# A change to a kernel

A Trainium2 kernel in Tile for eight cores. Each change is traced through the code before it is run; then its result is given, and at the end why.

## The inputs

From the reference program:

~~~python
kernel_name = 'mk_sandwich_d1_jaxref_r4_a0256f'
_drawn_inputs = setup_float32
def setup_float32(seed: int=0):
    np.random.seed(seed)
    _w = jnp.asarray
    def _L0_attn_setup():
        import jax, jax.numpy as jnp
        import numpy as np
        B, T, HID = (16, 128, 256)
        NH, NKV, D = (8, 4, 128)
        THETA = 10000.0
        def _rotate_half(x):
            x1, x2 = (x[..., :x.shape[-1] // 2], x[..., x.shape[-1] // 2:])
            return jnp.concatenate((-x2, x1), axis=-1)
        key = jax.random.key(0)
        k0, k1, k2, k3, k4 = jax.random.split(key, 5)
        s = 0.02
        return {'hidden_states': jax.random.normal(k0, (B, T, HID), dtype=jnp.float32), 'Wq': s * jax.random.normal(k1, (HID, NH * D), dtype=jnp.float32), 'Wk': s * jax.random.normal(k2, (HID, NKV * D), dtype=jnp.float32), 'Wv': s * jax.random.normal(k3, (HID, NKV * D), dtype=jnp.float32), 'Wo': s * jax.random.normal(k4, (NH * D, HID), dtype=jnp.float32)}
    _L0_attn_in = _L0_attn_setup()
    def _L0_ffn_setup():
        import jax, jax.numpy as jnp
        import numpy as np
        N_EXPERTS = 8
        TOP_K = 2
        D_MODEL = 256
        HIDDEN = 1024
        ROUTED_H = 256
        BATCH, SEQ = (2, 1024)
        key = jax.random.key(0)
        ks = jax.random.split(key, 8)
        std = 0.02
        return {'x': jax.random.normal(ks[0], (BATCH, SEQ, D_MODEL), dtype=jnp.float32), 'w12': std * jax.random.normal(ks[1], (N_EXPERTS, 2 * ROUTED_H, D_MODEL), dtype=jnp.float32), 'w3': std * jax.random.normal(ks[2], (N_EXPERTS, D_MODEL, ROUTED_H), dtype=jnp.float32), 'shared_w1': std * jax.random.normal(ks[3], (HIDDEN, D_MODEL), dtype=jnp.float32), 'shared_w2': std * jax.random.normal(ks[4], (HIDDEN, D_MODEL), dtype=jnp.float32), 'shared_w3': std * jax.random.normal(ks[5], (D_MODEL, HIDDEN), dtype=jnp.float32), 'router_w': std * jax.random.normal(ks[6], (N_EXPERTS, D_MODEL), dtype=jnp.float32), 'expert_bias': jnp.zeros((N_EXPERTS,), dtype=jnp.float32)}
    _L0_ffn_in = _L0_ffn_setup()
    _d = {'L0_attn_hidden_states': _L0_attn_in['hidden_states'], 'L0_attn_Wq': _L0_attn_in['Wq'], 'L0_attn_Wk': _L0_attn_in['Wk'], 'L0_attn_Wv': _L0_attn_in['Wv'], 'L0_attn_Wo': _L0_attn_in['Wo'], 'L0_ffn_w12': _L0_ffn_in['w12'], 'L0_ffn_w3': _L0_ffn_in['w3'], 'L0_ffn_shared_w1': _L0_ffn_in['shared_w1'], 'L0_ffn_shared_w2': _L0_ffn_in['shared_w2'], 'L0_ffn_shared_w3': _L0_ffn_in['shared_w3'], 'L0_ffn_router_w': _L0_ffn_in['router_w'], 'L0_ffn_expert_bias': _L0_ffn_in['expert_bias']}
    _x0 = _d['L0_attn_hidden_states']
    _d['L0_attn_hidden_states'] = jax.random.normal(jax.random.fold_in(jax.random.key(0), 1), (16, 512, 256), dtype=_x0.dtype)
    del _x0
    return _d
def setup_float32(seed=0):
    import zlib
    import numpy as np
    out = dict(_drawn_inputs(seed))
    spreads = {'L0_ffn_expert_bias': (0.0, 0.1)}
    factors = {}
    for name, (base, spread) in spreads.items():
        noise = np.random.default_rng([zlib.crc32(name.encode()), seed]).standard_normal(out[name].shape)
        drawn = base * np.exp(spread * noise) if base else spread * noise
        out[name] = jnp.asarray(drawn.astype(out[name].dtype))
    for name, factor in factors.items():
        out[name] = (out[name] * factor).astype(out[name].dtype)
    return out
def setup_inputs():
    return {k: jnp.asarray(v).astype(jnp.bfloat16) for k, v in setup_float32(0).items()}
~~~

## The kernel

This version passes the check below. Parts that the changes do not touch are left out, as marked.

~~~python
from contextlib import ExitStack
import numpy as np
import ml_dtypes
import concourse.bass as bass
from concourse import mybir
from concourse.libnrt import PhysicalAddress, logical_to_physical_core_id
from concourse.replica_groups import get_dma_mask_from_physical
BF = mybir.dt.bfloat16
F = mybir.dt.float32
I32 = mybir.dt.int32
U32 = mybir.dt.uint32
ALU = mybir.AluOpType
ACT = mybir.ActivationFunctionType
ET = mybir.EngineType
AX = mybir.AxisListType
EPS = 1e-5
NH, NKV, T, HID, E = 8, 4, 512, 256, 8
SCALE = 1.0 / float(np.sqrt(128.0))
# ... lines 19 to 24 left out
def rope_tables():
    d = np.arange(64, dtype=np.float64) * 2.0 / 128.0
    inv = 1.0 / 10000.0**d
    ang = np.outer(inv, np.arange(T, dtype=np.float64))
# ... lines 29 to 35 left out
def kernel(tc, ins, outs):
# ... lines 37 to 44 left out
    rx = nc.dram_tensor("rx", [7, 8, 128, 256], BF)
    es = ExitStack()
    with es:
        W = es.enter_context(tc.sbuf_pool(name="w", bufs=1))
        A = es.enter_context(tc.sbuf_pool(name="act", bufs=1))
        P = es.enter_context(tc.psum_pool(name="ps", bufs=1))
        att = ExitStack()
        Q = att.enter_context(tc.sbuf_pool(name="att", bufs=2))
        M = es.enter_context(tc.sbuf_pool(name="tmp", bufs=2, side="right"))
        def big(dt=F, n=1024):
            return P.tile([128, n], dt, name="big", tag="big", bufs=2)
        def sm(dt=F, n=512):
            return P.tile([128, n], dt, name="sm", tag="sm", bufs=4)
        es.enter_context(tc.manual_schedule(engines={ET.SP, ET.PE, ET.Pool, ET.DVE, ET.Activation}))
        xs = A.tile([128, 8, 256], BF, name="xs")
# ... lines 60 to 64 left out
        cs = W.tile([128, 2, T], BF, name="cs")
        wo = W.tile([128, 8, 256], BF, name="wo")
# ... lines 67 to 69 left out
        nc.sync.dma_start(out=xs[:, 0:2, :], in_=xv[:, 0:2, :])
        nc.scalar.dma_start(out=xs[:, 2:4, :], in_=xv[:, 2:4, :])
        nc.sync.dma_start(out=wk[:], in_=ins["L0_attn_Wk"][:, :].rearrange("(k p) n -> p k n", p=128))
        nc.scalar.dma_start(out=cst[:], in_=c_d[:, :])
        nc.sync.dma_start(out=xs[:, 4:8, :], in_=xv[:, 4:8, :])
# ... lines 75 to 79 left out
        ident, upper, ones = cst[:, 0:128], cst[:, 128:256], cst[:, 256:384]
        cosT, sinT = cs[:, 0, :], cs[:, 1, :]
        w1T = W.tile([128, 2, 1024], BF, name="w1T")
        w2T = W.tile([128, 2, 1024], BF, name="w2T")
# ... lines 84 to 86 left out
        neghalf = W.tile([128, 8], F, name="neghalf")
# ... lines 88 to 92 left out
        nc.vector.memset(neghalf[:], -0.5)
        nc.scalar.activation(out=warm[:], in_=epst[:, 0:1], func=ACT.Sqrt)
        pw = sm()
        for _ in range(18):
            nc.tensor.matmul(pw[:, 0:256], lhsT=zero[:, 0:128], rhs=zero[:], start=True, stop=True)
        vsb = Q.tile([128, 8, 4, 130], BF, name="vsb", bufs=1)
        nc.gpsimd.memset(vsb[:, :, :, 128:129], 1.0)
        def load_early():
            nc.sync.dma_start(out=wo[:], in_=ins["L0_attn_Wo"][:, :].rearrange("(k p) n -> p k n", p=128))
            nc.sync.dma_start_transpose(out=w1T[:], in_=ins["L0_ffn_shared_w1"][:, :])
            nc.sync.dma_start_transpose(out=w2T[:], in_=ins["L0_ffn_shared_w2"][:, :])
        def load_late():
            nc.sync.dma_start(out=rc[:], in_=rc_d[:, :])
            nc.sync.dma_start(out=biasb[:], in_=ins["L0_ffn_expert_bias"][:].rearrange("(o e) -> o e", o=1).broadcast_to([128, 8]))
            for b in range(2):
                nc.sync.dma_start(out=XS[b][:, :].rearrange("(n p) d -> p n d", p=128), in_=zero[:, None, :].broadcast_to([128, NT, 256]))
            nc.sync.dma_start_transpose(out=w3T[:], in_=ins["L0_ffn_shared_w3"][:, :])
# ... lines 110 to 127 stand in the diff
            rs = M.tile([128, 4], F, name="rs1")
            for n in range(4):
                stats(xs[:, 4 * b + n, :], mv[:, n, :])
            nc.scalar.activation(out=rs[:], in_=mv[:, :, 1], func=ACT.Sqrt, bias=epst[:, 0:1])
            nc.vector.reciprocal(out=rs[:], in_=rs[:])
            for n in range(4):
                nc.vector.tensor_scalar(out=xh[:, n, :], in0=xs[:, 4 * b + n, :], scalar1=mv[:, n, 0:1], scalar2=rs[:, n : n + 1], op0=ALU.subtract, op1=ALU.mult)
            return xh
        def ln_turn(b, xh, hh):
            pt = sm(BF, 1024)
            for n in (2 * hh, 2 * hh + 1):
                for k in range(2):
                    o = k * 256 + (n - 2 * hh) * 128
                    nc.tensor.transpose(pt[:, o : o + 128], xh[:, n, k * 128 : (k + 1) * 128], ident)
            c0 = b * 512 + hh * 256
            nc.scalar.copy(out=xT[:, :, c0 : c0 + 256], in_=pt[:, 0:512].rearrange("p (k t) -> p k t", k=2))
        turning = []
        def turn_step():
            if turning:
                turning.pop(0)()
        def qk_chunk(b, c, pool_t2):
            p = big()
            for i in range(2):
                h = 2 * c + i
# ... lines 152 to 158 stand in the diff
            nc.sync.dma_start(out=swp[0:64], in_=raw[64:128])
            nc.sync.dma_start(out=swp[64:128], in_=raw[0:64])
# ... lines 161 to 172 stand in the diff
            def pooled():
                second()
                turning.insert(1, both)
            turning.append(pooled if pool_t2 else rest)
        def v_tile(b, n):
# ... lines 178 to 184 stand in the diff
                yield
                if ci in (1, 2):
# ... lines 187 to 193 stand in the diff
        def attn(b):
            def score(g, widths, ptiles):
                p = big()
                tot = sum(w for _, w in widths)
                pt = Q.tile([128, 2, tot], BF, name=f"pt{widths[0][0]}", bufs=3)
# ... lines 199 to 205 stand in the diff
                for j, w in widths:
                    nc.gpsimd.affine_select(out=pt[:, :, off : off + 128], in_=pt[:, :, off : off + 128], pattern=[[0, 2], [1, 128]], compare_op=ALU.is_ge, fill=0.0, base=0, channel_multiplier=-1)
                    ptiles.append((pt, off))
                    off += w
            def weighted(g, i, ptiles):
                po = sm()
                for h in range(2):
# ... lines 213 to 223 stand in the diff
                yield
            for g in range(4):
                cur = []
                for w, rows in zip(PARTS, ((0, 1), (2,), (3,))):
                    if g < 3:
                        score(g + 1, w, cur)
                    for i in rows:
                        weighted(g, i, prev)
                    yield
                prev = cur
        def range_flag():
            ok = A.tile([128, 64], F, name="ok")
            okb = A.tile([128, 64], BF, name="okb")
            flat = rl[:].rearrange("p b n -> p (b n)")
            nc.vector.tensor_scalar(out=ok[:], in0=flat, scalar1=1e-20, scalar2=None, op0=ALU.is_ge)
            nc.vector.scalar_tensor_tensor(out=okb[:], in0=flat, scalar=1e30, in1=ok[:], op0=ALU.is_le, op1=ALU.mult)
            yield
            pf = sm()
            nc.tensor.matmul(pf[0:1, 0:64], lhsT=ones[:, 0:1], rhs=okb[:], start=True, stop=True)
            cnt = A.tile([1, 1], F, name="okc")
            nc.vector.tensor_reduce(out=cnt[:], in_=pf[0:1, 0:64], axis=AX.X, op=ALU.add)
            bad = flag["bad"] = A.tile([1, 1], I32, name="bad")
# ... lines 246 to 281 stand in the diff
            oTs, pas, rsa = {}, {}, {}
# ... lines 283 to 291 stand in the diff
                pa = pas[i] = sm()
                for h in range(8):
                    nc.tensor.matmul(pa[:, 0:256], lhsT=oTs[i][:, h, :], rhs=wo[:, h, :], start=(h == 0), stop=(h == 7))
                stats(pa[:, 0:256], mva[:, i, :])
                rsa[i] = rstd_of(mva[:, i, 1:2], 1, f"a{n}")
            def residual(i):
                n = 4 * b + i
                nc.vector.scalar_tensor_tensor(out=x1[:, n, :], in0=pas[i][:, 0:256], scalar=rsa[i][:], in1=xs[:, n, :], op0=ALU.mult, op1=ALU.add)
                stats(x1[:, n, :], mvb[:, i, :])
                rsb[i] = rstd_of(mvb[:, i, 1:2], 1, f"b{n}")
                nc.vector.scalar_tensor_tensor(out=nca[:, n : n + 1], in0=mva[:, i, 0:1], scalar=-1.0, in1=rsa[i][:], op0=ALU.mult, op1=ALU.mult)
            def normal(i):
                n = 4 * b + i
                nc.vector.tensor_scalar(out=xh2[:, n, :], in0=x1[:, n, :], scalar1=mvb[:, i, 0:1], scalar2=rsb[i][:], op0=ALU.subtract, op1=ALU.mult)
            def flip(i):
                n = 4 * b + i
                pt = sm(BF, 1024)
                for k in range(2):
                    nc.tensor.transpose(pt[:, k * 128 : (k + 1) * 128], xh2[:, n, k * 128 : (k + 1) * 128], ident)
                nc.scalar.copy(out=x2T[:, :, n * 128 : (n + 1) * 128], in_=pt[:, 0:256].rearrange("p (k t) -> p k t", k=2))
            fs = {"T": turn, "A": project, "B": residual, "C": normal, "F": flip}
            for slot in "T0 T1 A0 T2 A1 B0 T3 A2 B1 C0 A3 B2 C1 F0 B3 C2 F1 C3 F2 F3".split():
                fs[slot[0]](int(slot[1]))
                yield slot
        gate = A.tile([128, 8, 2], F, name="gate")
        idx = A.tile([128, 8, 2], I32, name="idx")
        eis = {}
        keep = {}
        def kept(name, b, shape, dt):
            if (name, b) not in keep:
                keep[name, b] = A.tile(shape, dt, name=f"{name}{b}")
            return keep[name, b]
        def route(b):
            pr = sm()
            for i in range(4):
                for k in range(2):
                    nc.tensor.matmul(pr[:, i * 8 : (i + 1) * 8], lhsT=x2T[:, k, (4 * b + i) * 128 : (4 * b + i + 1) * 128], rhs=rT[:, k, 0:8], start=(k == 0), stop=(k == 1))
            sc = kept("sc", b, [128, 4, 8], F)
            nc.scalar.activation(out=sc[:], in_=pr[:, 0:32].rearrange("p (i e) -> p i e", i=4), func=ACT.Tanh, scale=0.5)
            yield
            nc.vector.tensor_scalar(out=sc[:], in0=sc[:], scalar1=0.5, scalar2=0.5, op0=ALU.mult, op1=ALU.add)
            sel = M.tile([128, 4, 8], F, name="sel")
            nc.vector.tensor_tensor(out=sel[:], in0=sc[:], in1=biasb[:, None, :].broadcast_to([128, 4, 8]), op=ALU.add)
            m8 = M.tile([128, 4, 8], F, name="m8")
            mi = M.tile([128, 4, 8], U32, name="mi")
# ... lines 337 to 341 left out
            mf = M.tile([128, 4, 2], F, name="mf")
            nc.vector.tensor_copy(out=mf[:], in_=mi[:, :, 0:2])
            oh = kept("oh", b, [128, 4, 2, 8], F)
            nc.vector.tensor_tensor(out=oh[:], in0=mf[:, :, :, None].broadcast_to([128, 4, 2, 8]), in1=rc[:, None, None, 0:8].broadcast_to([128, 4, 2, 8]), op=ALU.is_equal)
            ohs = kept("ohs", b, [128, 4, 8], BF)
            nc.vector.tensor_tensor(out=ohs[:], in0=oh[:, :, 0, :], in1=oh[:, :, 1, :], op=ALU.add)
            yield
            pc = sm()
# ... lines 350 to 355 left out
            gt = M.tile([128, 8, 4], F, name="gt")
            nc.vector.tensor_tensor(out=gt[:], in0=pc[:, 32:40, None].broadcast_to([128, 8, 4]), in1=rc[:, None, 8:12].broadcast_to([128, 8, 4]), op=ALU.is_gt)
            nt = M.tile([128, 8], F, name="nt")
            nc.vector.tensor_reduce(out=nt[:], in_=gt[:], axis=AX.X, op=ALU.add)
            yield
            cm = M.tile([128, 8, 8], F, name="cm")
            nc.vector.tensor_tensor(out=cm[:], in0=nt[:, None, :].broadcast_to([128, 8, 8]), in1=rc[:, 12:76].rearrange("p (a b) -> p a b", a=8), op=ALU.mult)
            first = M.tile([128, 8], F, name="first")
            nc.vector.tensor_reduce(out=first[:], in_=cm[:], axis=AX.X, op=ALU.add)
            pm = M.tile([128, 4, 8], F, name="pm")
            nc.vector.scalar_tensor_tensor(out=pm[:], in0=first[:, None, :].broadcast_to([128, 4, 8]), scalar=128.0, in1=pc[:, 0:32].rearrange("p (i e) -> p i e", i=4), op0=ALU.mult, op1=ALU.add)
            yield
            pp = M.tile([128, 4, 2, 8], F, name="pp")
            nc.vector.tensor_tensor(out=pp[:], in0=oh[:], in1=pm[:, :, None, :].broadcast_to([128, 4, 2, 8]), op=ALU.mult)
            pf = M.tile([128, 4, 2], F, name="pf")
            nc.vector.tensor_reduce(out=pf[:], in_=pp[:], axis=AX.X, op=ALU.add)
            nc.vector.tensor_copy(out=idx[:, 4 * b : 4 * b + 4, :], in_=pf[:])
            yield
            last = M.tile([1, 8], F, name="last")
            nc.vector.tensor_tensor(out=last[:], in0=first[0:1, :], in1=nt[0:1, :], op=ALU.add)
            le = M.tile([1, 15, 8], F, name="le")
            nc.vector.tensor_tensor(out=le[:], in0=rc[0:1, 76:91, None].broadcast_to([1, 15, 8]), in1=last[:, None, :].broadcast_to([1, 15, 8]), op=ALU.is_ge)
            ef = M.tile([1, 16], F, name="ef")
            nc.vector.tensor_reduce(out=ef[:, 0:15], in_=le[:], axis=AX.X, op=ALU.add)
            ei = A.tile([1, 16], I32, name=f"ei{b}")
# ... lines 381 to 383 left out
            tg = M.tile([128, 4, 2, 8], F, name="tg")
            nc.vector.tensor_tensor(out=tg[:], in0=oh[:], in1=sc[:, :, None, :].broadcast_to([128, 4, 2, 8]), op=ALU.mult)
            nc.vector.tensor_reduce(out=gate[:, 4 * b : 4 * b + 4, :], in_=tg[:], axis=AX.X, op=ALU.add)
            yield
            sc_ins = []
            for i in range(4):
                for k in range(2):
                    n = 4 * b + i
                    d = nc.gpsimd.indirect_dma_start(out=XS[b][:, :], out_offset=bass.IndirectOffsetOnAxis(ap=idx[:, n, k : k + 1], axis=0), in_=xh2[:, n, :], in_offset=None)
# ... lines 393 to 397 left out
        hs_of = {}
        def shared_h(b):
            ts = slice(b * 512, (b + 1) * 512)
            hs = hs_of[b] = kept("hs", b, [128, 8, 512], BF)
            for j in range(8):
                p = big()
                for half in range(2):
                    for k in range(2):
                        wsrc = (w1T if half == 0 else w2T)[:, k, j * 128 : (j + 1) * 128]
                        nc.tensor.matmul(p[:, half * 512 : (half + 1) * 512], lhsT=wsrc, rhs=x2T[:, k, ts], start=(k == 0), stop=(k == 1))
                s = M.tile([128, 512], BF, name="silu", bufs=3)
                nc.scalar.activation(out=s[:], in_=p[:, 0:512], func=ACT.Silu)
                nc.vector.tensor_tensor(out=hs[:, j, :], in0=s[:], in1=p[:, 512:1024], op=ALU.mult)
                yield
        def shared_y(b, i, stop):
            py = sm()
            for j in range(8):
                nc.tensor.matmul(py[:, 0:256], lhsT=hs_of[b][:, j, i * 128 : (i + 1) * 128], rhs=w3T[:, j, :], start=(j == 0), stop=stop and j == 7)
            return py
        def sparse_load(b):
            xg = C.tile([128, 2, NT * 128], BF, name=f"xg{b}", bufs=1)
# ... lines 419 to 421 left out
        def sparse(b, xg):
            ev = {}
            def load_ids(u):
                if u < len(pairs):
                    t0, w = pairs[u]
                    _, vals = nc.values_load_multi_w_load_instructions(eis[b][0:1, t0 : t0 + w], engines=[ET.PE], min_val=0, max_val=7, skip_runtime_bounds_check_because="a count of experts clamped to 7")
# ... lines 428 to 430 left out
            def up(u):
                t0, w = pairs[u]
                p = big()
                for q in range(w):
                    t = t0 + q
                    for k in range(2):
                        nc.tensor.matmul(p[:, q * 512 : (q + 1) * 512], lhsT=xg[:, k, t * 128 : (t + 1) * 128], rhs=weT[:, bass.ds(ev[t], 1), k * 512 : (k + 1) * 512].rearrange("p o m -> p (o m)"), start=(k == 0), stop=(k == 1))
                pv = p[:].rearrange("p (q m) -> p q m", q=2)
                s = M.tile([128, 2, 256], BF, name="silu", bufs=3)
                nc.scalar.activation(out=s[:, 0:w, :], in_=pv[:, 0:w, 0:256], func=ACT.Silu)
                hps[u] = C.tile([128, 2, 256], BF, name="hp", bufs=3)
                nc.vector.tensor_tensor(out=hps[u][:, 0:w, :], in0=s[:, 0:w, :], in1=pv[:, 0:w, 256:512], op=ALU.mult)
            def flip(u):
                w = pairs[u][1]
                pt = sm(BF, 1024)
                for q in range(w):
                    for k in range(2):
                        nc.tensor.transpose(pt[:, (2 * q + k) * 128 : (2 * q + k + 1) * 128], hps[u][:, q, k * 128 : (k + 1) * 128], ident)
                hTs[u] = C.tile([128, 4, 128], BF, name="hT", bufs=3)
                nc.vector.tensor_copy(out=hTs[u][:, 0 : 2 * w, :], in_=pt[:, 0 : 256 * w].rearrange("p (a t) -> p a t", t=128))
            def down(u):
                t0, w = pairs[u]
                py = sm()
                for q in range(w):
                    for k in range(2):
                        nc.tensor.matmul(py[:, q * 256 : (q + 1) * 256], lhsT=hTs[u][:, 2 * q + k, :], rhs=weT[:, bass.ds(ev[t0 + q], 1), 1024 + k * 256 : 1024 + (k + 1) * 256].rearrange("p o m -> p (o m)"), start=(k == 0), stop=(k == 1))
                ys = C.tile([128, 2, 256], BF, name="ys", bufs=3)
                nc.scalar.copy(out=ys[:, 0:w, :], in_=py[:, 0 : 256 * w].rearrange("p (q d) -> p q d", d=256))
# ... lines 459 to 471 left out
        def gather(b, i):
            yg = C.tile([128, 2, 256], BF, name="yg", bufs=4)
            for k in range(2):
                n = 4 * b + i
                nc.gpsimd.indirect_dma_start(out=yg[:, k, :], out_offset=None, in_=YS[b][:, :], in_offset=bass.IndirectOffsetOnAxis(ap=idx[:, n, k : k + 1], axis=0))
            return yg
        mvy = A.tile([128, 8, 2], F, name="mvy")
        rsy = {}
        def gate_diag(n):
            dg = C.tile([128, 2, 128], BF, name="dg", bufs=4)
            for k in range(2):
                nc.vector.tensor_scalar(out=dg[:, k, :], in0=ident, scalar1=gate[:, n, k : k + 1], scalar2=None, op0=ALU.mult)
            return dg
        def add_routed(n, py, dg, yg, tail, held=None):
            if held is not None:
                nc.tensor.matmul(py[:, 0:256], lhsT=ident, rhs=held, start=True, stop=False)
            for k in range(2):
                nc.tensor.matmul(py[:, 0:256], lhsT=dg[:, k, :], rhs=yg[:, k, :], start=False, stop=(k == 1))
            stats(py[:, 0:256], mvy[:, n, :])
            if tail:
                rsy[n] = A.tile([128, 1], F, name=f"rsy{n}")
                nc.scalar.activation(out=rsy[n][:], in_=mvy[:, n, 1:2], func=ACT.Sqrt, bias=epst[:, 0:1])
                nc.vector.reciprocal(out=rsy[n][:], in_=rsy[n][:])
            else:
                rsy[n] = rstd_of(mvy[:, n, 1:2], 1, f"y{n}")
        def finish(n, py):
            acc = C.tile([128, 256], F, name="acc")
            cb = M.tile([128, 1], F, name="cb")
            nc.vector.scalar_tensor_tensor(out=acc[:], in0=py[:, 0:256], scalar=rsy[n][:], in1=x1[:, n, :], op0=ALU.mult, op1=ALU.add)
            nc.vector.scalar_tensor_tensor(out=cb[:], in0=mvy[:, n, 0:1], scalar=rsy[n][:], in1=nca[:, n : n + 1], op0=ALU.mult, op1=ALU.subtract, reverse1=True)
            nc.scalar.activation(out=osend[:, n, :], in_=acc[:], func=ACT.Identity, bias=cb[:])
        def step(gen, count=1):
            for _ in range(count):
                next(gen, None)
        def drain(gen):
            for _ in gen:
                pass
# ... lines 509 to 519 stand in the diff
        ln_turn(1, xh_1, 1)
        step(q0, 2)
        for _ in range(4):
            turn_step()
            step(q0)
        for _ in range(10):
            turn_step()
            step(q1)
        load_early()
        a0 = attn(0)
        for t in range(15):
            turn_step()
            step(a0)
        while turning:
            turn_step()
        load_late()
        prt = sm(BF, 1024)
        for k in range(2):
            nc.tensor.transpose(prt[:, k * 16 : k * 16 + 8], rw[:, k * 128 : (k + 1) * 128], ident[0:8, 0:8])
        nc.vector.tensor_copy(out=rT[:, :, 0:8], in_=prt[:, 0:32].rearrange("p (k e) -> p k e", k=2)[:, :, 0:8])
        a1, p0, r0 = attn(1), post(0), route(0)
# ... lines 541 to 567 stand in the diff
            py = shared_y(0, y0[0], True)
            nc.scalar.copy(out=ysh[:, y0[0], :], in_=py[:, 0:256])
            y0[0] += 1
        for what in plan.split():
            if what == "y":
                held_y()
            else:
                step({"p": p1, "r": r0, "s": r0, "t": r1, "h": h0}[what])
        drain(h0)
        drain(p1)
        drain(r0)
# ... lines 579 to 619 stand in the diff
                                osend[:, a:z, :],
                                remote_sem=cc.sems[pi],
                                pid=dst.pnc,
# ... lines 623 to 638 stand in the diff
                pys[i] = shared_y(1, i, False)
                add_routed(4 + i, pys[i], dgs[i], yg1[i], True)
                if i:
                    finish(3 + i, pys[i - 1])
                if i == 2:
# ... lines 644 to 647 stand in the diff
~~~

## The check

Each version is built for the chip and then run in the instruction-level simulator with its race detector on. The run must end, and the outputs must be finite and agree with the reference within bounds. A version can fail by a data race, a semaphore race, a deadlock, NaN or inf, wrong values, a read of memory that it has not written, or a refusal by the build. The simulator fills memory that was never written with NaN and refuses most reads of bytes that still belong to an earlier tile. Tile gives a tile its slot at its first write; tiles of one tag take their slots in the order in which the code first writes them, while other ready work may be reordered; a deadlock over slots is found when the kernel is built.

## Change 1, to the kernel above

~~~diff
--- before.py
+++ after.py
@@ -110,18 +110,20 @@
             for e in range(8):
                 nc.sync.dma_start_transpose(out=weT[:, e, 0:1024].rearrange("p (k h) -> p k h", k=2), in_=ins["L0_ffn_w12"][e, :, :])
                 nc.sync.dma_start_transpose(out=weT[:, e, 1024:1536].rearrange("p (k h) -> p k h", k=2), in_=ins["L0_ffn_w3"][e, :, :])
-        def rstd_of(var_ap, n, tag):
+        def rstd_into(r, var_ap, n):
             ve = M.tile([128, n], F, name="ve", tag=f"ve{n}", bufs=4)
             nc.gpsimd.tensor_tensor(out=ve[:], in0=var_ap, in1=epst[:, 0:n], op=ALU.add)
+            nc.gpsimd.tensor_tensor(out=r[:], in0=ve[:], in1=neghalf[:, 0:n], op=ALU.pow)
+        def rstd_of(var_ap, n, tag):
             r = A.tile([128, n], F, name="rs" + tag)
-            nc.gpsimd.tensor_tensor(out=r[:], in0=ve[:], in1=neghalf[:, 0:n], op=ALU.pow)
+            rstd_into(r, var_ap, n)
             return r
         def stats(src, mv_out):
             st = M.tile([128, 6], F, name="st", bufs=4)
             nc.vector.bn_stats(out=st[:], in_=src)
             nc.vector.bn_aggr(out=mv_out, in_=st[:])
         xT = A.tile([128, 2, 1024], BF, name="xT")
-        qk = Q.tile([128, 2, 12, T], BF, name="qk", bufs=1)
+        qk = Q.tile([128, 8, 3, T], BF, name="qk", bufs=1)
         def ln_in(b):
             mv = A.tile([128, 4, 2], F, name=f"mv1_{b}")
             xh = Q.tile([128, 4, 256], BF, name="xh")
@@ -152,7 +154,7 @@
                 for k in range(2):
                     wsrc = wq[:, k, h * 128 : (h + 1) * 128] if h < 8 else wk[:, k, (h - 8) * 128 : (h - 7) * 128]
                     nc.tensor.matmul(p[:, i * 512 : (i + 1) * 512], lhsT=wsrc, rhs=xT[:, k, b * 512 : (b + 1) * 512], start=(k == 0), stop=(k == 1))
-            sl = slice(2 * c, 2 * c + 2)
+            dst = qk[:, 4 * b + c, 0:2, :] if c < 4 else qk[:, 4 * b + 2 * c - 8 : 4 * b + 2 * c - 6, 2, :]
             raw = Q.tile([128, 2, T], BF, name="raw", bufs=3)
             swp = Q.tile([128, 2, T], BF, name="swp", bufs=7)
             nc.scalar.copy(out=raw[:], in_=p[:].rearrange("p (i t) -> p i t", i=2))
@@ -161,12 +163,12 @@
             cb = cosT[:, None, :].broadcast_to([128, 2, T])
             sb = sinT[:, None, :].broadcast_to([128, 2, T])
             t2 = Q.tile([128, 2, T], BF, name="t2", bufs=3)
-            nc.vector.tensor_tensor(out=qk[:, b, sl, :], in0=raw[:], in1=cb, op=ALU.mult)
+            nc.vector.tensor_tensor(out=dst, in0=raw[:], in1=cb, op=ALU.mult)
             def second():
                 eng = nc.gpsimd if pool_t2 else nc.vector
                 eng.tensor_tensor(out=t2[:], in0=swp[:], in1=sb, op=ALU.mult)
             def both():
-                nc.vector.tensor_tensor(out=qk[:, b, sl, :], in0=qk[:, b, sl, :], in1=t2[:], op=ALU.add)
+                nc.vector.tensor_tensor(out=dst, in0=dst, in1=t2[:], op=ALU.add)
             def rest():
                 second()
                 both()
@@ -178,7 +180,7 @@
             p = sm()
             for k in range(2):
                 nc.tensor.matmul(p[:], lhsT=xT[:, k, (4 * b + n) * 128 : (4 * b + n + 1) * 128], rhs=wv[:, k, :], start=(k == 0), stop=(k == 1))
-            nc.scalar.copy(out=vsb[:, 4 * b + n, :, 0:128], in_=p[:].rearrange("p (g d) -> p g d", g=4))
+            nc.scalar.copy(out=vsb[:, 4 * b : 4 * b + 4, n, 0:128], in_=p[:].rearrange("p (g d) -> p g d", g=4))
         def qkv(b):
             for ci, c in enumerate([4, 0, 1, 5, 2, 3]):
                 qk_chunk(b, c, ci in (1, 3, 5))
@@ -187,7 +189,7 @@
                     for n in (2 * ci - 2, 2 * ci - 1):
                         v_tile(b, n)
                         yield
-        osb = A.tile([128, 2, 4, 8, 128], BF, name="osb")
+        osb = A.tile([128, 8, 4, 2, 128], BF, name="osb")
         rl = A.tile([128, 2, 32], F, name="rl")
         rlv = rl[:].rearrange("p b (i h) -> p b i h", i=4)
         PARTS = ([(0, 512)], [(1, 384)], [(2, 256), (3, 128)])
@@ -199,7 +201,7 @@
                 for i in range(2):
                     off = 0
                     for j, w in widths:
-                        nc.tensor.matmul(p[:, i * 512 + off : i * 512 + off + w], lhsT=qk[:, b, 8 + g, j * 128 : (j + 1) * 128], rhs=qk[:, b, 2 * g + i, j * 128 : 512], start=True, stop=True)
+                        nc.tensor.matmul(p[:, i * 512 + off : i * 512 + off + w], lhsT=qk[:, 4 * b + g, 2, j * 128 : (j + 1) * 128], rhs=qk[:, 4 * b + g, i, j * 128 : 512], start=True, stop=True)
                         off += w
                 nc.scalar.activation(out=pt[:], in_=p[:].rearrange("p (i t) -> p i t", i=2)[:, :, 0:tot], func=ACT.Exp, scale=SCALE)
                 off = 0
@@ -213,11 +215,11 @@
                     for j in range(i + 1):
                         pt, off = ptiles[j]
                         s = off + (i - j) * 128
-                        nc.tensor.matmul(po[:, h * 129 : (h + 1) * 129], lhsT=pt[:, h, s : s + 128], rhs=vsb[:, 4 * b + j, g, 0:129], start=(j == 0), stop=(j == i))
+                        nc.tensor.matmul(po[:, h * 129 : (h + 1) * 129], lhsT=pt[:, h, s : s + 128], rhs=vsb[:, 4 * b + g, j, 0:129], start=(j == 0), stop=(j == i))
                 pov = po[:, 0:258].rearrange("p (h d) -> p h d", h=2)
                 r2 = rlv[:, b, i, 2 * g : 2 * g + 2]
                 nc.vector.reciprocal(out=r2, in_=pov[:, :, 128])
-                nc.vector.tensor_tensor(out=osb[:, b, i, 2 * g : 2 * g + 2, :], in0=pov[:, :, 0:128], in1=r2[:, :, None].broadcast_to([128, 2, 128]), op=ALU.mult)
+                nc.vector.tensor_tensor(out=osb[:, 4 * b + g, i, :, :], in0=pov[:, :, 0:128], in1=r2[:, :, None].broadcast_to([128, 2, 128]), op=ALU.mult)
             prev = []
             for w in PARTS:
                 score(0, w, prev)
@@ -246,36 +248,77 @@
             nc.vector.tensor_scalar(out=bad[:], in0=cnt[:], scalar1=BAD_AT, scalar2=None, op0=ALU.is_lt)
             yield
         flag = {}
-        def attn_true_max(b):
-            for h in range(8):
-                g = h // 2
-                for i in range(4):
-                    n = (i + 1) * 128
-                    p = sm()
-                    nc.tensor.matmul(p[:, 0:n], lhsT=qk[:, b, h, i * 128 : n], rhs=qk[:, b, 8 + g, 0:n], start=True, stop=True)
-                    s = Q.tile([128, 512], F, name="fs", tag="t2", bufs=3)
-                    nc.scalar.copy(out=s[:, 0:n], in_=p[:, 0:n])
-                    nc.gpsimd.affine_select(out=s[:, i * 128 : n], in_=s[:, i * 128 : n], pattern=[[-1, 128]], compare_op=ALU.is_ge, fill=-3.0e38, base=0, channel_multiplier=1)
-                    m = M.tile([128, 1], F, name="fm")
-                    nc.vector.tensor_reduce(out=m[:], in_=s[:, 0:n], axis=AX.X, op=ALU.max)
-                    nc.vector.tensor_scalar(out=s[:, 0:n], in0=s[:, 0:n], scalar1=m[:], scalar2=None, op0=ALU.subtract)
-                    pe = Q.tile([128, 1024], BF, name="fp", tag="raw", bufs=3)
-                    nc.scalar.activation(out=pe[:, 0:n], in_=s[:, 0:n], func=ACT.Exp, scale=SCALE)
-                    tp = sm(BF, 1024)
-                    for j in range(i + 1):
-                        nc.tensor.transpose(tp[:, j * 128 : (j + 1) * 128], pe[:, j * 128 : (j + 1) * 128], ident)
-                    ts = Q.tile([128, 1024], BF, name="ft", tag="raw", bufs=3)
-                    nc.vector.tensor_copy(out=ts[:, 0:n], in_=tp[:, 0:n])
-                    po = sm()
-                    for j in range(i + 1):
-                        nc.tensor.matmul(po[:, 0:129], lhsT=ts[:, j * 128 : (j + 1) * 128], rhs=vsb[:, 4 * b + j, g, 0:129], start=(j == 0), stop=(j == i))
-                    rr = M.tile([128, 1], F, name="fr")
-                    nc.vector.reciprocal(out=rr[:], in_=po[:, 128:129])
-                    nc.vector.tensor_scalar(out=osb[:, b, i, h, :], in0=po[:, 0:128], scalar1=rr[:], scalar2=None, op0=ALU.mult)
+        def one(ap):
+            return ap.rearrange("p o d -> p (o d)")
+        def attn_true_max():
+            with tc.For_i(0, 8) as bg:
+                for r in range(2):
+                    for i in range(4):
+                        n = (i + 1) * 128
+                        p = sm()
+                        nc.tensor.matmul(p[:, 0:n], lhsT=one(qk[:, bass.ds(bg, 1), r, i * 128 : n]), rhs=one(qk[:, bass.ds(bg, 1), 2, 0:n]), start=True, stop=True)
+                        s = Q.tile([128, 512], F, name="fs", tag="t2", bufs=3)
+                        nc.scalar.copy(out=s[:, 0:n], in_=p[:, 0:n])
+                        nc.gpsimd.affine_select(out=s[:, i * 128 : n], in_=s[:, i * 128 : n], pattern=[[-1, 128]], compare_op=ALU.is_ge, fill=-3.0e38, base=0, channel_multiplier=1)
+                        m = M.tile([128, 1], F, name="fm")
+                        nc.vector.tensor_reduce(out=m[:], in_=s[:, 0:n], axis=AX.X, op=ALU.max)
+                        nc.vector.tensor_scalar(out=s[:, 0:n], in0=s[:, 0:n], scalar1=m[:], scalar2=None, op0=ALU.subtract)
+                        pe = Q.tile([128, 1024], BF, name="fp", tag="raw", bufs=3)
+                        nc.scalar.activation(out=pe[:, 0:n], in_=s[:, 0:n], func=ACT.Exp, scale=SCALE)
+                        tp = sm(BF, 1024)
+                        for j in range(i + 1):
+                            nc.tensor.transpose(tp[:, j * 128 : (j + 1) * 128], pe[:, j * 128 : (j + 1) * 128], ident)
+                        ts = Q.tile([128, 1024], BF, name="ft", tag="raw", bufs=3)
+                        nc.vector.tensor_copy(out=ts[:, 0:n], in_=tp[:, 0:n])
+                        po = sm()
+                        for j in range(i + 1):
+                            nc.tensor.matmul(po[:, 0:129], lhsT=ts[:, j * 128 : (j + 1) * 128], rhs=one(vsb[:, bass.ds(bg, 1), j, 0:129]), start=(j == 0), stop=(j == i))
+                        rr = M.tile([128, 1], F, name="fr")
+                        nc.vector.reciprocal(out=rr[:], in_=po[:, 128:129])
+                        nc.vector.tensor_scalar(out=one(osb[:, bass.ds(bg, 1), i, r, :]), in0=po[:, 0:128], scalar1=rr[:], scalar2=None, op0=ALU.mult)
+        def post_again():
+            with tc.For_i(0, 4) as i:
+                pt = sm(BF, 1024)
+                for h in range(8):
+                    nc.tensor.transpose(pt[:, h * 128 : (h + 1) * 128], one(osb[:, h // 2, bass.ds(i, 1), h % 2, :]), ident)
+                oT = M.tile([128, 8, 128], BF, name="oT")
+                nc.scalar.copy(out=oT[:], in_=pt[:].rearrange("p (h t) -> p h t", h=8))
+                pa = sm()
+                for h in range(8):
+                    nc.tensor.matmul(pa[:, 0:256], lhsT=oT[:, h, :], rhs=wo[:, h, :], start=(h == 0), stop=(h == 7))
+                ma, mb = M.tile([128, 2], F, name="fma"), M.tile([128, 2], F, name="fmb")
+                ra, rb = M.tile([128, 1], F, name="fra"), M.tile([128, 1], F, name="frb")
+                xa = M.tile([128, 256], F, name="fxa", bufs=1)
+                stats(pa[:, 0:256], ma[:])
+                rstd_into(ra, ma[:, 1:2], 1)
+                nc.vector.scalar_tensor_tensor(out=xa[:], in0=pa[:, 0:256], scalar=ra[:], in1=one(xs[:, bass.ds(i, 1), :]), op0=ALU.mult, op1=ALU.add)
+                stats(xa[:], mb[:])
+                rstd_into(rb, mb[:, 1:2], 1)
+                nc.vector.tensor_copy(out=one(x1[:, bass.ds(i, 1), :]), in_=xa[:])
+                nc.vector.scalar_tensor_tensor(out=nca[:, bass.ds(i, 1)], in0=ma[:, 0:1], scalar=-1.0, in1=ra[:], op0=ALU.mult, op1=ALU.mult)
+                xb = M.tile([128, 256], BF, name="fxb", bufs=1)
+                nc.vector.tensor_scalar(out=xb[:], in0=xa[:], scalar1=mb[:, 0:1], scalar2=rb[:], op0=ALU.subtract, op1=ALU.mult)
+                nc.vector.tensor_copy(out=one(xh2[:, bass.ds(i, 1), :]), in_=xb[:])
+                pf = sm(BF, 1024)
+                for k in range(2):
+                    nc.tensor.transpose(pf[:, k * 128 : (k + 1) * 128], xb[:, k * 128 : (k + 1) * 128], ident)
+                for k in range(2):
+                    nc.scalar.copy(out=x2T[:, k, bass.ds(i * 128, 128)], in_=pf[:, k * 128 : (k + 1) * 128])
+        def shared_h_again(b, units):
+            hs = hs_of[b]
+            with tc.For_i(0, units) as j:
+                p = big()
+                for half in range(2):
+                    for k in range(2):
+                        nc.tensor.matmul(p[:, half * 512 : (half + 1) * 512], lhsT=(w1T, w2T)[half][:, k, bass.ds(j * 128, 128)], rhs=x2T[:, k, b * 512 : (b + 1) * 512], start=(k == 0), stop=(k == 1))
+                s = M.tile([128, 512], BF, name="silu", bufs=3)
+                nc.scalar.activation(out=s[:], in_=p[:, 0:512], func=ACT.Silu)
+                nc.vector.tensor_tensor(out=one(hs[:, bass.ds(j, 1), :]), in0=s[:], in1=p[:, 512:1024], op=ALU.mult)
         x1 = A.tile([128, 8, 256], F, name="x1")
         nca = A.tile([128, 8], F, name="nca")
         xh2 = A.tile([128, 8, 256], BF, name="xh2")
         x2T = A.tile([128, 2, 1024], BF, name="x2T")
+        turns = {}
         def post(b):
             mva = A.tile([128, 4, 2], F, name=f"mva{b}")
             mvb = A.tile([128, 4, 2], F, name=f"mvb{b}")
@@ -283,9 +326,11 @@
             def turn(i):
                 pt = sm(BF, 1024)
                 for h in range(8):
-                    nc.tensor.transpose(pt[:, h * 128 : (h + 1) * 128], osb[:, b, i, h, :], ident)
-                oTs[i] = M.tile([128, 8, 128], BF, name="oT")
+                    nc.tensor.transpose(pt[:, h * 128 : (h + 1) * 128], osb[:, 4 * b + h // 2, i, h % 2, :], ident)
+                if i not in oTs:
+                    oTs[i] = M.tile([128, 8, 128], BF, name="oT")
                 nc.scalar.copy(out=oTs[i][:], in_=pt[:].rearrange("p (h t) -> p h t", h=8))
+            turns[b] = turn
             rsb = {}
             def project(i):
                 n = 4 * b + i
@@ -509,11 +554,11 @@
         def own_store(a, z):
             nc.sync.dma_start(out=out[a * 128 : z * 128, :].rearrange("(n p) d -> p n d", p=128), in_=osend[:, a:z, :])
         xh_0 = ln_in(0)
+        ln_turn(0, xh_0, 0)
+        ln_turn(0, xh_0, 1)
         xh_1 = ln_in(1)
         nc.scalar.activation(out=warm[:], in_=epst[:, 0:1], func=ACT.Exp)
         q0, q1 = qkv(0), qkv(1)
-        ln_turn(0, xh_0, 0)
-        ln_turn(0, xh_0, 1)
         step(q0, 2)
         ln_turn(1, xh_1, 0)
         step(q0, 2)
@@ -541,27 +586,29 @@
         for t in range(15):
             step(p0, 2)
             step(a1)
-            if t >= 12:
+            if t >= 13:
                 step(r0)
         drain(a1)
-        h0, f = shared_h(0), range_flag()
+        h0, f, p1 = shared_h(0), range_flag(), post(1)
         step(f)
         step(h0)
         step(f)
-        step(h0)
-        rv = nc.values_load(flag["bad"][0:1, 0:1], engines=[ET.PE, ET.Activation, ET.DVE, ET.Pool], min_val=0, max_val=1, skip_runtime_bounds_check_because="a comparison result")
+        step(p1, 2)
+        step(r0)
+        step(h0, 2)
+        rv = nc.values_load(flag["bad"][0:1, 0:1], min_val=0, max_val=1, skip_runtime_bounds_check_because="a comparison result")
         with tc.If(rv > 0):
-            attn_true_max(0)
-            attn_true_max(1)
-            drain(post(0))
-            again = shared_h(0)
-            step(again, 2)
+            attn_true_max()
+            post_again()
+            shared_h_again(0, 3)
+            turns[1](0)
+            turns[1](1)
             again = route(0)
             step(again, 3)
         att.close()
         C = es.enter_context(tc.sbuf_pool(name="moe", bufs=2))
-        p1, r1 = post(1), route(1)
-        plan = "p p h p r p p p h r p p p h r p p p h r p p p h r p p p h p p s s s s s s s s t h t y t y t y t y t"
+        r1 = route(1)
+        plan = "p p r p p h r p p p r s h p p r s p s p h s p s r p s h p s p s h p p t h t y t y t y t y t t t"
         y0 = [0]
         ysh = C.tile([128, 4, 256], BF, name="ysh", bufs=1)
         def held_y():
@@ -579,41 +626,46 @@
         xg0 = sparse_load(0)
         s0 = sparse(0, xg0)
         step(s0)
-        step(r1, 2)
         drain(r1)
         step(s0, 3)
         xg1 = sparse_load(1)
         drain(s0)
         yg0 = [gather(0, i) for i in range(4)]
+        dg0 = [gate_diag(i) for i in range(4)]
         s1 = sparse(1, xg1)
-        drain(s1)
+        step(s1, 9)
+        pys = {}
         h1 = shared_h(1)
-        step(h1)
-        pys = {}
-        yg1 = []
-        dg0 = [gate_diag(i) for i in range(4)]
-        for i in range(4):
+        def routed_0(i):
             pys[i] = sm()
             add_routed(i, pys[i], dg0[i], yg0[i], False, held=ysh[:, i, :])
-            yg1.append(gather(1, i))
-            step(h1)
-            finish(i, pys[i])
+        routed_0(0)
+        step(s1)
+        routed_0(1)
+        finish(0, pys[0])
+        drain(s1)
+        step(h1)
+        routed_0(2)
+        finish(1, pys[1])
+        step(h1)
+        routed_0(3)
+        finish(2, pys[2])
+        step(h1)
+        finish(3, pys[3])
         own_store(0, 4)
         rxp = rx[:, :, :, :].rearrange("r n p d -> r p n d")
         od = out.rearrange("(r n p) d -> r n p d", p=128, n=8)
         pieces = [(0, 4), (4, 6), (6, 8)]
         with tc.collective(replica_groups=[list(range(8))], shared_outs=[rx[:, :, :, :]], shared_ins=[xg1[:]], sems=len(pieces)) as cc:
-            def ship(which):
+            def ship(sends, takes):
                 for arm in tc.SwitchCoreId([ET.Pool, ET.SP]):
                     rank = arm.logical % 8
                     base = arm.logical - rank
                     def phys(r):
                         return PhysicalAddress.from_phys(logical_to_physical_core_id(base + r, arm.node_id_4), node_id=arm.node_id_4)
-                    if not rank and 0 in which:
-                        cc.wait_entry_barrier(synchronizes=[])
-                    for pi in which:
-                        a, z = pieces[pi]
-                        if rank:
+                    if rank:
+                        for pi in sends:
+                            a, z = pieces[pi]
                             dst = phys(0)
                             cc.remote_dma(
                                 rxp[rank - 1, :, a:z, :],
@@ -623,16 +675,18 @@
                                 routing_id=dst.rid,
                                 dma_engine_mask=get_dma_mask_from_physical(arm.pa.phys, dst.phys),
                             )
-                        else:
-                            tot = sum(bin(get_dma_mask_from_physical(phys(r).phys, arm.pa.phys)).count("1") for r in range(1, 8))
-                            cc.wait_inc(cc.sems[pi], tot, acquire=[rx[:, a:z, :, :]])
-                            if pi == 0:
-                                for r in range(1, 8):
-                                    nc.sync.dma_start(out=od[r, a:z, :, :], in_=rx[r - 1, a:z, :, :])
-                            else:
-                                nc.sync.dma_start(out=od[1:8, a:z, :, :], in_=rx[:, a:z, :, :])
-            ship([0])
+                        continue
+                    if 0 in takes:
+                        cc.wait_entry_barrier(synchronizes=[])
+                    tot = sum(bin(get_dma_mask_from_physical(phys(r).phys, arm.pa.phys)).count("1") for r in range(1, 8))
+                    for pi in takes:
+                        a, z = pieces[pi]
+                        cc.wait_inc(cc.sems[pi], tot, acquire=[rx[:, a:z, :, :]])
+                        nc.sync.dma_start(out=od[1:8, a:z, :, :], in_=rx[:, a:z, :, :])
+            ship([0], [])
+            yg1 = [gather(1, i) for i in range(4)]
             drain(h1)
+            ship([], [0])
             nc.scalar.activation(out=warm[:], in_=epst[:, 0:1], func=ACT.Sqrt)
             dgs = [gate_diag(4 + i) for i in range(4)]
             for i in range(4):
@@ -644,4 +698,4 @@
                     own_store(4, 6)
             finish(7, pys[3])
             own_store(6, 8)
-            ship([1, 2])
+            ship([1, 2], [1, 2])
~~~

### Trace

1. Hunks in order.
- `rstd_into` is split out of `rstd_of`, with the same two Pool operations.
- `qk` becomes [128, 8, 3, T]. `qk_chunk` writes through `dst`.
- `v_tile` writes `vsb[:, 4b:4b+4, n, 0:128]`.
- `osb` becomes [128, 8, 4, 2, 128]. `score` and `weighted` are reindexed.
- `attn_true_max` becomes a `For_i`. `post_again` and `shared_h_again` are new, and they use tags `sm`, `oT`, `big`, `silu`, `fxa`, `fxb` and others.
- `turn` reuses `oTs[i]` if it is present, and `turns` is added.
- `ln_turn(0, ...)` moves ahead of `ln_in(1)`.
- `r0` takes two steps in the loop and one later. `p1` starts before the `If`. `values_load` names no engines. The plan string is new.
- `step(r1, 2)` is gone, routed block 0 is interleaved with `s1` and `h1`, and `ship` takes sends and takes.

2. Does `dst` cover every qk slot once? For b=0, c=0 it is qk[:, 0, 0:2], heads 0 and 1. For c=3 it is qk[:, 3, 0:2]. For c=4 it is qk[:, 0:2, 2], and for c=5 it is qk[:, 2:4, 2]. At b=1 everything shifts by 4. `score` reads `qk[:, 4 * b + g, 2, ...]` and `qk[:, 4 * b + g, i, ...]`, which are K head g and Q head 2g+i. `dst` is bound per call, so the deferred `both` keeps its own slice.

3. vsb: tile n writes groups 4b..4b+3 at row n, 4x128 elements from p's 512 columns. `weighted` reads `vsb[:, 4 * b + g, j, 0:129]`. The ones column is set by a memset over both middle axes, so it survives the axis swap.

4. osb: the write is `osb[:, 4 * b + g, i, :, :]`, shape [128,2,128]. The read is `osb[:, 4 * b + h // 2, i, h % 2, :]`. Head 5 is group 2, row 1 on both sides.

5. `ln_turn(0, ...)` earlier: it reads xh_0, which the preceding `ln_in(0)` wrote, plus `ident` and xT. The sm tiles are copied out by ScalarE at once. Nothing in `ln_in(1)` feeds it.

6. `r0`: steps fall at t=13 and t=14, then one after `step(p1, 2)`, three in all before the `If`. The branch steps `again` three times. p0's 20 slots are finished at t=9, so x2T columns 0..511 exist before t=13. Lines 337 to 341 are left out, so where the third step stops exactly is not visible. The count is the old one either way.

7. h0: `step(h0)` and `step(h0, 2)` give units 0, 1 and 2, and `shared_h_again(0, 3)` redoes these three. Their `silu` and `big` tiles have had their last reader by then.

8. Which tiles of p1 are live across the `If`? `step(p1, 2)` runs slots T0 and T1. Each runs `oTs[i] = M.tile([128, 8, 128], BF, name="oT")` followed by a ScalarE copy. M is opened with `bufs=2` and this call gives no other count, so tag `oT` has two slots. post(0) finished with its four oT tiles at A3, so the slots go to p1's oTs[0] and oTs[1].
Their readers are the matmuls `lhsT=oTs[i][:, h, :]` in `project`, slots A0 and A1. Those are issued by the first and third "p" of the plan, after the `If`. Inside the `If`, `turns[1](0)` and `turns[1](1)` write the same two tiles again, because `if i not in oTs` skips a new tile. So each tile's last accessor lies beyond the `If`.

9. Does anything in the branch ask for that tag meanwhile? `post_again` runs before `turns[1](0)` and has `oT = M.tile([128, 8, 128], BF, name="oT")`, written by `nc.scalar.copy(out=oT[:], ...)`. Same pool, same name, no `bufs` or `tag`.
On the first trip of its loop the `oT` copy is the third claim on two slots:
- slot 0 is held by oTs[0] until A0's matmuls;
- slot 1 is held by oTs[1] until A1's matmuls;
- the copy needs one of them.

A0 stands after the `If` in the fixed order that `tc.manual_schedule` gives all five engines, and the `If` is scheduled as a unit. A0 cannot move before `post_again`, and the copy cannot take a slot before A0. This is a cycle. That the flag is 0 at run time does not help, since slots are assigned while building, for the branch too. In the passing code p1 was created after the `If`, so no oT tile was live across it and `drain(post(0))` inside had both slots free.

10. Is the name truly the tag? `rstd_of` makes many tiles in A with `bufs=1`, told apart only by `name="rs" + tag`, and `kept` does the same with `f"{name}{b}"`. Equal names in one pool, with no `tag` or `offset`, therefore share slots, and the cycle stands.

11. Other ring demand in the branch: `sm` has four slots, and at most three are used together in `attn_true_max`. `sel`, `m8`, `mi` and `mf` have two slots. These suffice.

12. Plan string: the "p" tokens before the first "t" are 2, 2, 3, 2, then six single ones, then 2, which makes 17. With T0 and T1 that is 19 of 20 slots, so F3 is not yet issued. The first "t" runs `route(1)`, whose i=3 matmuls read `x2T[:, k, 896:1024]`. Only F3 writes those columns in this pass, and it comes with `drain(p1)` afterwards. The old plan had 20 "p" tokens before its first "t". So a second fault exists: in simulation the router of batch 1 would read unwritten x2T.

13. h units: three before the plan, five up to "p p t", and the next "h" finds the generator finished. The first "y" has all eight hs rows.

14. Tail: `routed_0` keeps at most two pys tiles live, `yg` and `dg` have four slots each with their readers issued before reuse, and `ship` keeps rank 0's barrier ahead of its first `wait_inc`. Lines inside `sparse` are left out, so its step count is not checked.

15. Weighing: two faults stand. The oT cycle in step 9 is independent of data and is met when the build assigns slots. The unwritten read in step 12 needs a simulation that this build should not reach. The forecast is a deadlock over the `oT` slots at build, with the read of unwritten x2T as the next in line.

Verdict before the run: it deadlocks (chance of passing: 3 in 100).

### Result

The version deadlocked.

~~~text
concourse.bass_interp.DeadlockException: Deadlock detected!
Tile oT_1384 (needed by I-1363, BassTileLoopBlock from kernel.py::280) is waiting for a slot of tag 'oT' (without tag= or offset=, a tile's tag is its name) of pool 'tmp' (bufs=2); all of that tag's slots are held by oT_1116, oT_1127.
If the tiles on a line above must be live at the same time, raise bufs= for their tag or give some of them another tag.
Core 0, ins I-1423, BassTileLoopBlock from kernel.py::309 deadlocked waiting for instruction I-1421, InstTensorCopy from kernel.py::306 to complete in instruction I-1423
Core 0, ins I-1423, BassTileLoopBlock from kernel.py::309 deadlocked waiting for instruction I-1422, InstTensorCopy from kernel.py::306 to complete in instruction I-1423
Core 0, ins I-1423, BassTileLoopBlock from kernel.py::309 deadlocked waiting for instruction I-1365, BassTileBranchHintPlaceholder from kernel.py::280 to start in instruction I-1423
Core 0, ins I-1423, BassTileLoopBlock from kernel.py::309 deadlocked waiting for instruction I-1366, BassTileBranchHintPlaceholder from kernel.py::280 to start in instruction I-1423
Core 0, ins I-1444, InstMatmult from kernel.py::329 deadlocked waiting for instruction I-1419, InstMatmult from kernel.py::304 to start in instruction I-1444
Core 0, ins I-1444, In
~~~

## Trying a fix

Step 9 found it: oT_1116 and oT_1127 are p1's tiles, and oT_1384 is the claim by `post_again`'s loop, I-1363. The branch needs storage outside that ring; idle `raw` has it. Step 12's early `route(1)` needs one more "p". The message is cut at I-1444.

~~~diff
--- before.py
+++ after.py
@@ -282,5 +282,5 @@
                 for h in range(8):
                     nc.tensor.transpose(pt[:, h * 128 : (h + 1) * 128], one(osb[:, h // 2, bass.ds(i, 1), h % 2, :]), ident)
-                oT = M.tile([128, 8, 128], BF, name="oT")
+                oT = Q.tile([128, 8, 128], BF, name="fo", tag="raw", bufs=3)
                 nc.scalar.copy(out=oT[:], in_=pt[:].rearrange("p (h t) -> p h t", h=8))
                 pa = sm()
@@ -609,5 +609,5 @@
         C = es.enter_context(tc.sbuf_pool(name="moe", bufs=2))
         r1 = route(1)
-        plan = "p p r p p h r p p p r s h p p r s p s p h s p s r p s h p s p s h p p t h t y t y t y t y t t t"
+        plan = "p p r p p h r p p p r s h p p r s p s p h s p s r p s h p s p s h p p p t h t y t y t y t y t t t"
         y0 = [0]
         ysh = C.tile([128, 4, 256], BF, name="ysh", bufs=1)
~~~

`raw` tiles hold 1024 bf16 elements, exactly the new tile, so no space is added; Q closes after the `If`, and all earlier `raw` readers precede it. `oT` then serves only p1's two held tiles. Eighteen "p" tokens plus two steps run all 20 slots before `route(1)`. The remaining risk is the reordered tail and `ship` with empty arms, whose surrounding lines are partly left out; passing is more likely than not. Chance of passing: 75 in 100.

The patched version passed the check.

The run confirms that no deadlock over slots is left and that the lengthened plan passes; neither hunk was tested alone, nor was the patched version run on a chip. It cures the fault and gives up no overlap that the change brought. "The branch needs storage outside that ring" is false: a third `oT` slot would also break the cycle. "`oT` then serves only p1's two held tiles" is false too: `post(0)`'s four and p1's T2 and T3 use it.

## Why change 1 failed

A tile holds its slot until its last accessor. An `If` is scheduled as a unit, so a tile written before it and accessed after it in the fixed order that `tc.manual_schedule` gives keeps its slot throughout the branch. Here `p1`'s T0 and T1 tiles fill both `oT` slots until A0 and A1, and the loop of `post_again` claims one more. Before the change, `p1` was created after the `If`, so `drain(post(0))` inside it found both slots free.

The second fault has its own rule: a read takes what earlier writes in program order left, so F3 has to precede `route(1)`. The old plan had 20 "p" tokens before its first "t".

On a chip. The build stops while the instructions are being ordered, so no program exists and nothing reaches a chip.

The trace in hindsight. The forecast was right. Steps 8 and 9 decided it, and the message settles step 10's inference that equal names, with no `tag` or `offset`, share slots. One detail is false: step 5 lists `xT` among what `ln_turn` reads, but its `nc.scalar.copy(out=xT[:, :, c0 : c0 + 256], ...)` writes `xT`; the step's conclusion stands.

Step 12's second fault recounts correctly, but no run showed it: the build stopped first, and the patched version has "p p p t", which gives 18 + 2 = 20 slots before `route(1)`.

Step 6 rested in part on left-out lines 337 to 341, and step 14 left the count inside `sparse` unchecked.

To carry over. When a generator is advanced across a conditional block, list the tiles it leaves with accesses after the block, and check, for each pool and tag, whether the block itself needs more tiles, even if the branch is not taken at run time. Also recount the generator's steps before the first consumer of each of its outputs.
